# Preparing the first two experts' weights: which engine makes the high and low halves, when, and how the first expert GEMM waits for them

A Trainium2 kernel in raw Bass, reviewed for correctness before it was run.

## The reference

~~~python
import numpy as np
import jax
import jax.numpy as jnp
def _softmax(x, axis=-1):
    return jax.nn.softmax(x, axis=axis)
def _gelu(x):
    return jax.nn.gelu(x, approximate=True)
def _silu(x):
    return jax.nn.silu(x)
def _sigmoid(x):
    return jax.nn.sigmoid(x)
def _layernorm(x, axis=-1, eps=1e-05):
    m = jnp.mean(x, axis=axis, keepdims=True)
    v = jnp.var(x, axis=axis, keepdims=True)
    return (x - m) / jnp.sqrt(v + eps)
def _scatter_add(tgt, idx, src, axis=0):
    return tgt.at[idx].add(src)
def _segment_sum(src, seg, n):
    return jax.ops.segment_sum(src, seg, n)
kernel_name = 'mk_adaln_ffn_d1_seqx_r2_c54201'
def setup_inputs(seed: int=0):
    np.random.seed(seed)
    _w = jnp.asarray
    def _rec_inputs():
        import jax
        import jax.numpy as jnp
        _rk = jax.random.key(seed)
        x = -0.000125 + 0.9999 * jax.random.normal(jax.random.fold_in(_rk, 1), (8, 512, 1024), jnp.float32)
        _lenS = 512 - jax.random.randint(jax.random.fold_in(_rk, 7), (8,), 0, max(1, 512 // 4) + 1, jnp.int32)
        _lenS2 = 512 - jax.random.randint(jax.random.fold_in(_rk, 8), (8,), 0, max(1, 512 // 4) + 1, jnp.int32)
        cond_2048 = 0.000782532 + 0.100527 * jax.random.normal(jax.random.fold_in(_rk, 11), (8, 1024), jnp.float32)
        return (x, cond_2048)
    x, cond_2048 = _rec_inputs()
    def _L0_cond_setup():
        import jax, jax.numpy as jnp
        import numpy as np
        key = jax.random.key(seed)
        k1, k2, k3 = jax.random.split(key, 3)
        B, L, D, K = (4, 2048, 1024, 4)
        x = jax.random.normal(k1, (B, L, D), dtype=jnp.float32)
        w = jax.random.normal(k2, (K, 1, D), dtype=jnp.float32) * 0.1
        b = jax.random.normal(k3, (D,), dtype=jnp.float32) * 0.1
        return {'x': x, 'w': w, 'b': b}
    _L0_cond_all = _L0_cond_setup()
    _L0_cond_in = {k: v for k, v in _L0_cond_all.items() if k in ('b',)}
    del _L0_cond_all
    def _L0_ffn_setup():
        import jax, jax.numpy as jnp
        import numpy as np
        B, S, H, E = (2, 2048, 1024, 8)
        key = jax.random.key(seed)
        k1, k2, k3 = jax.random.split(key, 3)
        x = jax.random.normal(k1, (B, S, H), dtype=jnp.float32)
        w_router = jax.random.normal(k2, (E, H), dtype=jnp.float32) * (1.0 / np.sqrt(H))
        w_experts = jax.random.normal(k3, (E, H, H), dtype=jnp.float32) * (1.0 / np.sqrt(H))
        return {'x': x, 'w_router': w_router, 'w_experts': w_experts}
    _L0_ffn_all = _L0_ffn_setup()
    _L0_ffn_in = {k: v for k, v in _L0_ffn_all.items() if k in ('w_router', 'w_experts')}
    del _L0_ffn_all
    return {'x': x, 'cond_2048': cond_2048, 'L0_cond_b': _L0_cond_in['b'], 'L0_ffn_w_router': _L0_ffn_in['w_router'], 'L0_ffn_w_experts': _L0_ffn_in['w_experts']}
def reference(x, cond_2048, L0_cond_b, L0_ffn_w_router, L0_ffn_w_experts):
    import jax
    import jax.numpy as jnp
    def _L0_cond_ref(x, w, b):
        import jax, jax.numpy as jnp
        import numpy as np
        K = w.shape[0]
        D = x.shape[-1]
        y = jax.lax.conv_general_dilated(x, w, window_strides=(1,), padding=[(K - 1, 0)], feature_group_count=D, dimension_numbers=('NWC', 'WIO', 'NWC'))
        return y + b
    def _L0_ffn_ref(x, w_router, w_experts):
        import jax, jax.numpy as jnp
        import numpy as np
        B, S, H, E = (2, 2048, 1024, 8)
        logits = jnp.einsum('bsh,eh->bse', x, w_router)
        idx = jnp.argmax(logits, axis=-1)
        all_out = jnp.einsum('bsh,efh->bsef', x, w_experts)
        out = jnp.take_along_axis(all_out, idx[:, :, None, None], axis=2)[:, :, 0, :]
        return out
    x = x + _L0_ffn_ref(_L0_cond_ref(x, cond_2048[:, None, :], L0_cond_b), L0_ffn_w_router, L0_ffn_w_experts)
    return x
_drawn_inputs = setup_inputs
def setup_inputs(seed=0):
    import zlib
    import numpy as np
    out = dict(_drawn_inputs(seed))
    spreads = {}
    factors = {}
    for name, (base, spread) in spreads.items():
        noise = np.random.default_rng([zlib.crc32(name.encode()), seed]).standard_normal(out[name].shape)
        drawn = base * np.exp(spread * noise) if base else spread * noise
        out[name] = jnp.asarray(drawn.astype(out[name].dtype))
    for name, factor in factors.items():
        out[name] = (out[name] * factor).astype(out[name].dtype)
    return out
~~~

## The kernel before

This version passed the check below.

~~~python
from contextlib import ExitStack
import numpy as np
import concourse.bass as bass
from concourse import mybir
ALU = mybir.AluOpType
ACT = mybir.ActivationFunctionType
AX = mybir.AxisListType
F32 = mybir.dt.float32
F32R = mybir.dt.float32r
BF16 = mybir.dt.bfloat16
I32 = mybir.dt.int32
U32 = mybir.dt.uint32
P = 128
BATCH, SEQ, H, TAPS, EXPERTS = 8, 512, 1024, 8, 8
TOKENS = BATCH * SEQ
HC = H // P
TILES = TOKENS // P
PAD = TAPS - 1
HALF = 512
GROUP = 2
GROUPS = BATCH // GROUP
TPG = GROUP * SEQ // P
MOST_SLOTS = (TOKENS + EXPERTS * (P - 1)) // P
RING = 2
ROUNDS = -(-MOST_SLOTS // RING)
SLOTS = ROUNDS * RING + 1
HI, LO = 0, 1
WBUFS = 2
RAW = HC
W_SIZE = 2 * HC * H
PE_COUNT = [0, 0, 5, 5, 0, 0, 4, 4]
PE_TAPS = [list(range(n)) for n in PE_COUNT]
ACT_TAP = TAPS - 1
DVE_TAPS = [[k for k in range(TAPS) if k >= n and (n or k != ACT_TAP)] for n in PE_COUNT]
PE_CHUNKS = [c for c in range(HC) if PE_COUNT[c]]
N_PE = len(PE_CHUNKS)
assert N_PE % 2 == 0
DIAG = {ck: n for n, ck in enumerate((c, k) for c in range(HC) for k in PE_TAPS[c])}
LAG = 4
C_IDENT, C_BEFORE, C_ONES, C_IOTA = 0, P, 2 * P, 3 * P
C_FIRST = 4 * P
C_SLOT = C_FIRST + EXPERTS
C_TILE = C_SLOT + SLOTS
C_ROW = C_TILE + TILES
C_SPLIT = C_ROW + 1
C_CARRY = C_SPLIT + TILES
N_CONST = C_CARRY + EXPERTS * TILES
def shape_constants():
    c = np.zeros((P, N_CONST), np.float32)
    c[:, C_IDENT:C_IDENT + P] = np.eye(P)
    c[:, C_BEFORE:C_BEFORE + P] = np.triu(np.ones((P, P)), 1)
    c[:, C_ONES:C_ONES + P] = 1.0
    c[:, C_IOTA:C_IOTA + P] = np.arange(P)
    c[:, C_FIRST:C_FIRST + EXPERTS] = EXPERTS - np.arange(EXPERTS)
    c[:, C_SLOT:C_SLOT + SLOTS] = np.arange(SLOTS)
    c[:, C_TILE:C_TILE + TILES] = np.arange(TILES) + 1
    c[:, C_ROW] = np.arange(P)
    c[:, C_SPLIT:C_SPLIT + TILES] = P * np.arange(TILES)
    c[:, C_CARRY:C_CARRY + EXPERTS * TILES] = (np.arange(EXPERTS * TILES) % TILES > 0)
    return c
def dve_schedule():
    lanes = [[(c, k) for c in range(n, HC, 2) for k in DVE_TAPS[c]] for n in range(2)]
    order, last, done = [], {}, {}
    for n in range(max(map(len, lanes))):
        for lane in lanes:
            if n < len(lane):
                c, k = lane[n]
                order.append((c, k, last.get(c)))
                last[c] = len(order) - 1
                done[c] = len(order)
    return order, done
DVE_ORDER, DVE_DONE = dve_schedule()
DVE_PER_GROUP = len(DVE_ORDER)
def build(nc, x_t, x_rows, conv_w, conv_b, router, experts, consts, out):
    ctx = ExitStack()
    with ctx:
        def sb(name, shape, dt=F32):
            return ctx.enter_context(nc.sbuf_tensor(name, shape, dt))
        def sem(name):
            return ctx.enter_context(nc.semaphore(name))
        y_dram = nc.dram_tensor("y_dram", [TOKENS, H], F32, kind="Internal").ap()
        x_size, y_size = HC * GROUP * (PAD + SEQ), HC * GROUP * SEQ
        w_at = -(-nc.sbuf_base // 32) * 32
        w_all = sb("w_all", [P, max(WBUFS * W_SIZE, (WBUFS - 1) * W_SIZE + x_size + y_size)], F32R)
        assert nc.sbuf_base >= w_at + 4 * WBUFS * W_SIZE
        conv_at = w_at + 4 * (WBUFS - 1) * W_SIZE
        x_sb = nc.alloc_sbuf_tensor_at("x_sb", [P, HC, GROUP, PAD + SEQ], F32, offset=conv_at)
        y_t = nc.alloc_sbuf_tensor_at("y_t", [P, HC, GROUP, SEQ], F32, offset=conv_at + 4 * x_size)
        w_raw = sb("w_raw", [P, RAW, H])
        rows = sb("rows", [P, 2 * RING, H])
        y_row, x_row = rows[:, 0:RING, :], rows[:, RING:2 * RING, :]
        stage = [rows[:, 2 * n:2 * n + 2, :].rearrange("p a n -> p (a n)").rearrange("p (j n) -> p j n", j=TPG)
                 for n in range(2)]
        ys_at = -(-nc.sbuf_base // 32) * 32
        ys = sb("ys", [P, 2, RING, HC, P], F32R)
        assert len(DIAG) * P <= 2 * RING * HC * P and nc.sbuf_base >= ys_at + 4 * 2 * RING * HC * P
        diag = nc.alloc_sbuf_tensor_at("diag", [P, len(DIAG), P], F32, offset=ys_at)
        cst = sb("cst", [P, N_CONST])
        taps = sb("taps", [P, HC, TAPS])
        bias = sb("bias", [P, HC])
        wr = sb("wr", [P, HC, EXPERTS])
        logits = sb("logits", [P, TILES, EXPERTS])
        top = sb("top", [P, TILES])
        pick = sb("pick", [P, TILES, EXPERTS])
        place = sb("place", [P, EXPERTS, TILES])
        chosen = sb("chosen", [P, TILES, EXPERTS], BF16)
        before = sb("before", [P, 2 * P], BF16)
        scan = sb("scan", [P, EXPERTS, TILES])
        small = sb("small", [P, 6, EXPERTS])
        many = sb("many", [P, EXPERTS, TILES])
        pos = sb("pos", [P, TILES])
        pos_i = sb("pos_i", [P, 3, TILES], I32)
        slot_cmp = sb("slot_cmp", [P, SLOTS, EXPERTS])
        slot_f = sb("slot_f", [P, SLOTS])
        slot_expert = sb("slot_expert", [P, SLOTS], I32)
        slot_first = sb("slot_first", [P, SLOTS], I32)
        ids = sb("ids", [P, 4, SLOTS])
        ids_i = sb("ids_i", [P, SLOTS], I32)
        idx = sb("idx", [P, 2, RING], I32)
        last_round = sb("last_round", [P, 3], I32)
        full_rounds = sb("full_rounds", [P, 1], I32)
        w_sb = w_all[:, 0:WBUFS * W_SIZE]
        ident = cst[:, C_IDENT:C_IDENT + P]
        x_flat = x_sb[:, :, :, :].rearrange("p c b s -> p (c b s)")
        nA, nB = TILES * P // 2, TILES * SLOTS
        row_hot = x_flat[:, 0:nA].bitcast(BF16).rearrange("p (t r) -> p t r", t=TILES)
        slot_hot = x_flat[:, nA:nA + nB].bitcast(BF16).rearrange("p (t s) -> p t s", t=TILES)
        slot_eq = x_flat[:, nA + nB:nA + 2 * nB].rearrange("p (t s) -> p t s", t=TILES)
        ps = ctx.enter_context(nc.psum_tensor("ps", [P, 8, HALF], F32))
        conv_ps = [ps[:, 2 * n:2 * n + 2, :] for n in range(2)]
        logit_ps = ps[:, 4, 0:TILES * EXPERTS].rearrange("p (t e) -> p t e", t=TILES)
        rank_ps = ps[:, 0, 0:EXPERTS * TILES]
        total_ps = ps[:, 1, 0:EXPERTS * TILES]
        ids_ps = ps[:, 2, 0:2 * SLOTS]
        turn_ps = [ps[:, 6 + h, :] for h in range(2)]
        turn_both = ps[:, 6:8, :].rearrange("p a n -> p (a n)")
        out_ps = [ps[:, 2 * k:2 * k + 2, :].rearrange("p a n -> p (a n)") for k in range(RING)]
        taps_in = sem("taps_in")
        bias_in = sem("bias_in")
        const_in = sem("const_in")
        router_in = sem("router_in")
        before_ready = sem("before_ready")
        diag_ready = sem("diag_ready")
        pads_zero = sem("pads_zero")
        x_in = [sem(f"x_in{c}") for c in range(HC)]
        conv_mm = sem("conv_mm")
        conv_seed = sem("conv_seed")
        taps_done = sem("taps_done")
        turned = sem("turned")
        turn_copied = sem("turn_copied")
        logit_done = sem("logit_done")
        y_out = [sem(f"y_out{n}") for n in range(2)]
        route_step = sem("route_step")
        chosen_ready = sem("chosen_ready")
        ranked = sem("ranked")
        slot_known = sem("slot_known")
        hot_ready = sem("hot_ready")
        row_hot_ready = sem("row_hot_ready")
        ids_done = sem("ids_done")
        slots_ready = sem("slots_ready")
        ids_ready = sem("ids_ready")
        raw_in = [sem(f"raw_in{n}") for n in range(RAW)]
        w_hi = sem("w_hi")
        w_split = sem("w_split")
        idx_ready = sem("idx_ready")
        dma_allowed = sem("dma_allowed")
        y_got = [sem(f"y_got{n}") for n in range(RING)]
        x_got = [sem(f"x_got{n}") for n in range(RING)]
        ys_turned = sem("ys_turned")
        ys_hi = sem("ys_hi")
        ys_lo = sem("ys_lo")
        gemm_done = sem("gemm_done")
        res_done = sem("res_done")
        row_out = [sem(f"row_out{n}") for n in range(RING)]
        block = ctx.enter_context(nc.Block())
        HOT = 8
        LOW_SECOND = 4
        def pe_units(g, c):
            return g * N_PE + sum(m <= c for m in PE_CHUNKS)
        @block.sync
        def _(sp):
            def load_x(g, c):
                src = x_t[g, c] if isinstance(g, int) else x_t[bass.ds(g, 1), c].rearrange("g p b s -> (g p) b s")
                sp.dma_start(x_sb[:, c, :, PAD:], src).then_inc(x_in[c], 16)
            def load_raw(e, c, first):
                if not first:
                    sp.wait_ge(w_split, e * HC + (c + 1 - RAW))
                src = (experts[e, :, c, :] if isinstance(e, int)
                       else experts[bass.ds(e, 1), :, c, :].rearrange("e p f -> (e p) f"))
                sp.dma_start(w_raw[:, c % RAW, :], src).then_inc(raw_in[c % RAW], 16)
            def store_y(g, m):
                sp.wait_ge(turn_copied, (g * HC + 2 * m + 2) * 2)
                sp.dma_start(y_dram[bass.ds(g * (TPG * P), TPG * P), 2 * m * P:(2 * m + 2) * P]
                             .rearrange("(j p) n -> p j n", p=P), stage[m % 2]).then_inc(y_out[m % 2], 16)
            sp.dma_start(taps[:, :, :], conv_w).then_inc(taps_in, 16)
            load_x(0, 0)
            sp.dma_start(bias[:, :], conv_b).then_inc(bias_in, 16)
            load_x(0, 1)
            sp.dma_start(cst[:, :], consts).then_inc(const_in, 16)
            load_x(0, 2)
            sp.dma_start(wr[:, :, :], router).then_inc(router_in, 16)
            for c in range(3, HC):
                load_x(0, c)
            for c in range(HC):
                load_raw(0, c, True)
            with sp.Fori(0, GROUPS - 1) as g:
                for c in range(HC):
                    sp.wait_ge(taps_done, g * DVE_PER_GROUP + DVE_DONE[c])
                    load_x(g + 1, c)
                    if c % 2 == 1 and c > 2:
                        store_y(g, (c - 3) // 2)
                store_y(g, HC // 2 - 1)
            for m in range(HC // 2):
                store_y(GROUPS - 1, m)
            with sp.Fori(1, EXPERTS) as e:
                for c in range(HC):
                    load_raw(e, c, False)
        @block.scalar
        def _(act):
            act.wait_ge(taps_in, 16)
            act.wait_ge(bias_in, 16)
            act.wait_ge(pads_zero, 1)
            def seed(g, c, first):
                if not first:
                    act.wait_ge(logit_done, (g - 1) * HC + c + 1)
                if PE_COUNT[c]:
                    act.wait_ge(conv_mm, pe_units(g, c))
                    nc.scalar.activation(y_t[:, c, :, :], conv_ps[PE_CHUNKS.index(c) % 2], ACT.Identity,
                                         bias=bias[:, c:c + 1]).then_inc(conv_seed, 1)
                else:
                    act.wait_ge(x_in[c], (g + 1) * 16)
                    nc.scalar.activation(y_t[:, c, :, :], x_sb[:, c, :, ACT_TAP:ACT_TAP + SEQ], ACT.Identity,
                                         bias=bias[:, c:c + 1], scale=taps[:, c, ACT_TAP:ACT_TAP + 1]).then_inc(conv_seed, 1)
            def copy_out(g, c, first):
                for h in range(2):
                    act.wait_ge(turned, (g * HC + c) * 2 + h + 1)
                    if c % 2 == 0 and h == 0 and not (first and c < 4):
                        act.wait_ge(y_out[c // 2 % 2], g * 32 + c // 4 * 16)
                    nc.scalar.copy(stage[c // 2 % 2][:, 4 * h:4 * h + 4, c % 2 * P:(c % 2 + 1) * P],
                                   turn_ps[h].rearrange("p (j n) -> p j n", j=TPG // 2)).then_inc(turn_copied, 1)
            def high(e, buf, c):
                act.wait_ge(raw_in[c % RAW], (e * (HC // RAW) + (c // RAW + 1)) * 16)
                nc.scalar.copy(w_sb[:, bass.ds(buf * W_SIZE + c * H, H)], w_raw[:, c % RAW, :]).then_inc(w_hi, 1)
            for c in range(HC):
                seed(0, c, True)
                if c >= LAG:
                    copy_out(0, c - LAG, True)
            for c in range(HC):
                high(0, 0, c)
            with act.Fori(1, GROUPS) as g:
                for c in range(HC):
                    seed(g, c, False)
                    copy_out(g - (c < LAG), (c - LAG) % HC, False)
            for c in range(LAG, HC):
                copy_out(GROUPS - 1, c, False)
            act.wait_ge(ids_ready, 1)
            for c in range(HC):
                high(1, 1, c)
            act.wait_ge(slots_ready, 1)
            def slot(i, k, first):
                t = i * RING + k
                act.wait_ge(ys_turned, t + 1)
                if not first:
                    act.wait_ge(gemm_done, i * RING + (k + 1 - RING))
                nc.scalar.copy(ys[:, HI, k, :, :].rearrange("p c s -> p (c s)"), turn_both).then_inc(ys_hi, 1)
                if first and k == 0:
                    return
                new = act.value_load(slot_first[0:1, bass.ds(t - 1, 1)], min_val=0, max_val=1)
                with act.If(new == 1):
                    e = act.value_load(slot_expert[0:1, bass.ds(t - 1, 1)], min_val=1, max_val=EXPERTS - 2)
                    act.wait_ge(gemm_done, t - 1)
                    for c in range(HC):
                        high(e + 1, (e + 1) % WBUFS, c)
            for k in range(RING):
                slot(0, k, True)
            last = act.value_load(last_round[0:1, 2:3], min_val=0, max_val=ROUNDS - 1)
            with act.Fori(1, ROUNDS) as i:
                with act.If(i < last + 1):
                    for k in range(RING):
                        slot(i, k, False)
        @block.vector
        def _(dve):
            nc.vector.memset(x_sb[:, :, :, 0:PAD], 0.0).then_inc(pads_zero, 1)
            dve.wait_ge(taps_in, 16)
            dve.wait_ge(pads_zero, 1)
            with dve.Fori(0, GROUPS) as g:
                for c, k, before in DVE_ORDER:
                    if before is None:
                        dve.wait_ge(x_in[c], (g + 1) * 16)
                        dve.wait_ge(conv_seed, g * HC + c + 1)
                    else:
                        dve.wait_ge(taps_done, g * DVE_PER_GROUP + before + 1)
                    y = y_t[:, c, :, :]
                    nc.vector.scalar_tensor_tensor(out=y, in0=x_sb[:, c, :, k:k + SEQ], scalar=taps[:, c, k:k + 1],
                                                   in1=y, op0=ALU.mult, op1=ALU.add).then_inc(taps_done, 1)
            def low(e, buf, c):
                dve.wait_ge(w_hi, e * HC + c + 1)
                nc.vector.tensor_tensor(w_sb[:, bass.ds(buf * W_SIZE + (HC + c) * H, H)], w_raw[:, c % RAW, :],
                                        w_sb[:, bass.ds(buf * W_SIZE + c * H, H)].bitcast(F32), ALU.subtract
                                        ).then_inc(w_split, 1)
            steps = [0]
            def step(ins):
                steps[0] += 1
                ins.then_inc(route_step, 1)
                dve.wait_ge(route_step, steps[0])
            def per_token(a):
                return a.unsqueeze(2).to_broadcast([P, TILES, EXPERTS])
            def per_tile(a):
                return a.unsqueeze(1).to_broadcast([P, TILES, EXPERTS])
            dve.wait_ge(logit_done, GROUPS * HC)
            step(nc.vector.tensor_copy(logits[:, :, :], logit_ps))
            step(nc.vector.tensor_reduce(top[:, :], logits[:, :, :], AX.X, ALU.max))
            step(nc.vector.tensor_tensor(pick[:, :, :], logits[:, :, :], per_token(top[:, :]), ALU.is_equal))
            step(nc.vector.tensor_tensor(pick[:, :, :], pick[:, :, :], per_tile(cst[:, C_FIRST:C_FIRST + EXPERTS]), ALU.mult))
            step(nc.vector.tensor_reduce(top[:, :], pick[:, :, :], AX.X, ALU.max))
            step(nc.vector.tensor_scalar(top[:, :], top[:, :], 1.0, None, ALU.max))
            nc.vector.tensor_tensor(chosen[:, :, :], per_token(top[:, :]), per_tile(cst[:, C_FIRST:C_FIRST + EXPERTS]),
                                    ALU.is_equal).then_inc(chosen_ready, 1)
            dve.wait_ge(ranked, 1)
            flat = scan[:, :, :].rearrange("p e t -> p (e t)")
            step(nc.vector.tensor_tensor_scan(flat, cst[:, C_CARRY:C_CARRY + EXPERTS * TILES], total_ps, 0.0, ALU.mult, ALU.add))
            step(nc.vector.tensor_tensor(many[:, :, :], scan[:, :, TILES - 1].unsqueeze(2).to_broadcast([P, EXPERTS, TILES]),
                                         cst[:, C_SPLIT:C_SPLIT + TILES].unsqueeze(1).to_broadcast([P, EXPERTS, TILES]),
                                         ALU.is_gt))
            step(nc.vector.tensor_reduce(small[:, 2, :], many[:, :, :], AX.X, ALU.add))
            step(nc.vector.tensor_scalar(small[:, 2, :], small[:, 2, :], 1.0, None, ALU.max))
            end, start = small[:, 0, :], small[:, 3, :]
            step(nc.vector.tensor_tensor_scan(end, cst[:, C_ONES:C_ONES + EXPERTS], small[:, 2, :], 0.0, ALU.mult, ALU.add))
            step(nc.vector.tensor_tensor(start, end, small[:, 2, :], ALU.subtract))
            step(nc.vector.scalar_tensor_tensor(out=place[:, :, :], in0=start.unsqueeze(2).to_broadcast([P, EXPERTS, TILES]),
                                                scalar=float(P), in1=scan[:, :, :], op0=ALU.mult, op1=ALU.add))
            step(nc.vector.tensor_tensor(place[:, :, :].rearrange("p e t -> p (e t)"), rank_ps,
                                         place[:, :, :].rearrange("p e t -> p (e t)"), ALU.add))
            step(nc.vector.tensor_tensor(pick[:, :, :], place[:, :, :].rearrange("p e t -> p t e"), chosen[:, :, :], ALU.mult))
            step(nc.vector.tensor_reduce(pos[:, :], pick[:, :, :], AX.X, ALU.add))
            step(nc.vector.tensor_copy(pos_i[:, 0, :], pos[:, :]))
            step(nc.vector.tensor_scalar(pos_i[:, 1, :], pos_i[:, 0, :], P - 1, None, ALU.bitwise_and))
            step(nc.vector.tensor_scalar(pos_i[:, 2, :], pos_i[:, 0, :], 7, None, ALU.logical_shift_right))
            nc.vector.tensor_tensor(slot_eq, pos_i[:, 2, :].unsqueeze(2).to_broadcast([P, TILES, SLOTS]),
                                    cst[:, C_SLOT:C_SLOT + SLOTS].unsqueeze(1).to_broadcast([P, TILES, SLOTS]),
                                    ALU.is_equal).then_inc(slot_known, 1)
            dve.wait_ge(slot_known, 1)
            nc.vector.tensor_scalar(slot_hot[:, :, 0:SLOTS], slot_eq, cst[:, C_ROW:C_ROW + 1], None, ALU.mult
                                    ).then_inc(hot_ready, 1)
            for t in range(0, TILES, HOT):
                nc.vector.tensor_tensor(row_hot[:, t:t + HOT, :], pos_i[:, 1, t:t + HOT].unsqueeze(2).to_broadcast([P, HOT, P]),
                                        cst[:, C_IOTA:C_IOTA + P].unsqueeze(1).to_broadcast([P, HOT, P]), ALU.is_equal
                                        ).then_inc(row_hot_ready, 1)
            dve.wait_ge(ids_done, 1)
            step(nc.vector.tensor_copy(ids[:, 0:2, :].rearrange("p a s -> p (a s)"), ids_ps))
            step(nc.vector.tensor_scalar(ids[:, 2, :], ids[:, 1, :], 0.5, float(2 * TOKENS), ALU.is_lt, ALU.mult))
            step(nc.vector.scalar_tensor_tensor(out=ids[:, 3, :], in0=ids[:, 1, :], scalar=float(P), in1=ids[:, 0, :],
                                                op0=ALU.mult, op1=ALU.add))
            nc.vector.scalar_tensor_tensor(out=ids_i[:, :], in0=ids[:, 3, :], scalar=float(-P), in1=ids[:, 2, :],
                                           op0=ALU.add, op1=ALU.add).then_inc(ids_ready, 1)
            def per_slot(a, n):
                return a.unsqueeze(1).to_broadcast([P, SLOTS, n])
            def slots(n):
                return cst[:, C_SLOT:C_SLOT + SLOTS].unsqueeze(2).to_broadcast([P, SLOTS, n])
            step(nc.vector.tensor_tensor(slot_cmp[:, :, :], slots(EXPERTS), per_slot(end, EXPERTS), ALU.is_ge))
            step(nc.vector.tensor_reduce(slot_f[:, :], slot_cmp[:, :, :], AX.X, ALU.add))
            step(nc.vector.tensor_scalar(slot_expert[:, :], slot_f[:, :], float(EXPERTS - 1), None, ALU.min))
            step(nc.vector.tensor_tensor(slot_cmp[:, :, 0:EXPERTS - 2], slots(EXPERTS - 2),
                                         per_slot(start[:, 1:EXPERTS - 1], EXPERTS - 2), ALU.is_equal))
            step(nc.vector.tensor_reduce(slot_f[:, :], slot_cmp[:, :, 0:EXPERTS - 2], AX.X, ALU.add))
            step(nc.vector.tensor_copy(slot_first[:, :], slot_f[:, :]))
            step(nc.vector.tensor_copy(last_round[:, 0:1], end[:, EXPERTS - 1:EXPERTS]))
            step(nc.vector.tensor_scalar(last_round[:, 1:2], last_round[:, 0:1], -1.0, None, ALU.add))
            step(nc.vector.tensor_scalar(full_rounds[:, :], last_round[:, 0:1], RING.bit_length() - 1, None,
                                         ALU.logical_shift_right))
            nc.vector.tensor_scalar(last_round[:, 2:3], last_round[:, 1:2], RING.bit_length() - 1, None, ALU.logical_shift_right
                                    ).then_inc(slots_ready, 1)
            for c in range(LOW_SECOND):
                low(1, 1, c)
            dve.wait_ge(slots_ready, 1)
            def residual(i, k):
                dve.wait_ge(gemm_done, i * RING + k + 1)
                dve.wait_ge(x_got[k], (i + 1) * 16)
                nc.vector.tensor_tensor(x_row[:, k, :], out_ps[k], x_row[:, k, :], ALU.add).then_inc(res_done, 1)
            def slot(i, k, first):
                t = i * RING + k
                dve.wait_ge(ys_hi, t + 1)
                nc.vector.tensor_tensor(ys[:, LO, k, :, :].rearrange("p c s -> p (c s)"), turn_both,
                                        ys[:, HI, k, :, :].rearrange("p c s -> p (c s)").bitcast(F32), ALU.subtract
                                        ).then_inc(ys_lo, 1)
                if first and k == 0:
                    for c in range(LOW_SECOND, HC):
                        low(1, 1, c)
                    return
                if not first:
                    residual(i - 1, k)
                new = dve.value_load(slot_first[0:1, bass.ds(t - 1, 1)], min_val=0, max_val=1)
                with dve.If(new == 1):
                    e = dve.value_load(slot_expert[0:1, bass.ds(t - 1, 1)], min_val=1, max_val=EXPERTS - 2)
                    for c in range(HC):
                        low(e + 1, (e + 1) % WBUFS, c)
            for k in range(RING):
                slot(0, k, True)
            last = dve.value_load(last_round[0:1, 2:3], min_val=0, max_val=ROUNDS - 1)
            full = dve.value_load(full_rounds[0:1, 0:1], min_val=0, max_val=ROUNDS)
            with dve.Fori(1, ROUNDS) as i:
                with dve.If(i < last + 1):
                    for k in range(RING):
                        slot(i, k, False)
            residual(last, 0)
            with dve.If(last < full):
                residual(last, 1)
        @block.tensor
        def _(pe):
            pe.wait_ge(const_in, 16)
            pe.wait_ge(router_in, 16)
            pe.wait_ge(pads_zero, 1)
            def conv(g, c, first):
                n = PE_CHUNKS.index(c)
                if first:
                    pe.wait_ge(diag_ready, 1 + DIAG[c, PE_TAPS[c][-1]])
                pe.wait_ge(x_in[c], (g + 1) * 16)
                if not (first and n < 2):
                    back = PE_CHUNKS[n - 2 if n >= 2 else N_PE - 1 - (N_PE - 1 - n) % 2]
                    pe.wait_ge(conv_seed, (g if n >= 2 else g - 1) * HC + back + 1)
                for b in range(GROUP):
                    for k in PE_TAPS[c]:
                        mm = nc.tensor.matmul(conv_ps[n % 2][:, b, :], diag[:, DIAG[c, k], :], x_sb[:, c, b, k:k + SEQ],
                                              start=(k == PE_TAPS[c][0]), stop=(k == PE_TAPS[c][-1]))
                mm.then_inc(conv_mm, 1)
            def add_logits(g, c):
                pe.wait_ge(taps_done, g * DVE_PER_GROUP + DVE_DONE[c])
                y = y_t[:, c, :, :].rearrange("p b s -> p (b s)")
                for j in range(TPG):
                    mm = nc.tensor.matmul(ps[:, 4, bass.ds((g * TPG + j) * EXPERTS, EXPERTS)], y[:, j * P:(j + 1) * P],
                                          wr[:, c, :], start=(c == 0 and j == 0), stop=(c == HC - 1 and j == TPG - 1),
                                          skip_group_check=True)
                mm.then_inc(logit_done, 1)
            def turn_y(g, c, first):
                y = y_t[:, c, :, :].rearrange("p b s -> p (b s)")
                for h in range(2):
                    if not (first and c == 0):
                        pe.wait_ge(turn_copied, (g * HC + c) * 2 + h - 1)
                    for q in range(TPG // 2):
                        j = h * (TPG // 2) + q
                        tr = nc.tensor.transpose(turn_ps[h][:, q * P:(q + 1) * P], y[:, j * P:(j + 1) * P], ident)
                    tr.then_inc(turned, 1)
            for c in range(HC):
                if PE_COUNT[c]:
                    conv(0, c, True)
                if c >= LAG:
                    add_logits(0, c - LAG)
                    turn_y(0, c - LAG, True)
            with pe.Fori(1, GROUPS) as g:
                for c in range(HC):
                    if PE_COUNT[c]:
                        conv(g, c, False)
                    add_logits(g - (c < LAG), (c - LAG) % HC)
                    turn_y(g - (c < LAG), (c - LAG) % HC, False)
            for c in range(LAG, HC):
                add_logits(GROUPS - 1, c)
            for c in range(LAG, HC - 1):
                turn_y(GROUPS - 1, c, False)
            pe.wait_ge(chosen_ready, 1)
            hot = chosen[:, :, :].rearrange("p t e -> p e t")
            pe.wait_ge(before_ready, 2)
            nc.tensor.matmul(total_ps, before[:, P:], hot, start=True, stop=True)
            nc.tensor.matmul(rank_ps, before[:, 0:P], hot, start=True, stop=True).then_inc(ranked, 1)
            turn_y(GROUPS - 1, HC - 1, False)
            pe.wait_ge(hot_ready, 2)
            for t in range(TILES):
                if t % HOT == 0:
                    pe.wait_ge(row_hot_ready, t // HOT + 1)
                mm = nc.tensor.matmul(ids_ps, row_hot[:, t, :], slot_hot[:, t, :], start=(t == 0), stop=(t == TILES - 1))
            mm.then_inc(ids_done, 1)
            def turn(i, k, first):
                pe.wait_ge(y_got[k], (i + 1) * 16)
                if not first:
                    pe.wait_ge(ys_lo, i * RING + k)
                for c in range(HC):
                    tr = nc.tensor.transpose(turn_ps[c // 4][:, c % 4 * P:(c % 4 + 1) * P],
                                             y_row[:, k, c * P:(c + 1) * P], ident)
                tr.then_inc(ys_turned, 1)
            def gemm(i, k, first):
                e = pe.value_load(slot_expert[0:1, bass.ds(i * RING + k, 1)], min_val=0, max_val=EXPERTS - 1)
                pe.wait_ge(ys_lo, i * RING + k + 1)
                pe.wait_ge(w_split, (e + 1) * HC)
                if not first:
                    pe.wait_ge(res_done, i * RING + (k + 1 - RING))
                at = (e % WBUFS) * W_SIZE
                for c in range(HC):
                    for a, b in ((HI, HI), (HI, LO), (LO, HI)):
                        for f in range(2):
                            mm = nc.tensor.matmul(out_ps[k][:, f * HALF:(f + 1) * HALF], ys[:, a, k, c, :],
                                                  w_sb[:, bass.ds(at + ((b * HC + c) * H + f * HALF), HALF)],
                                                  start=(c == 0 and (a, b) == (HI, HI)),
                                                  stop=(c == HC - 1 and (a, b) == (LO, HI)))
                mm.then_inc(gemm_done, 1)
            pe.wait_ge(slots_ready, 1)
            turn(0, 0, True)
            for k in range(RING):
                turn((k + 1) // RING, (k + 1) % RING, False)
                gemm(0, k, True)
            last = pe.value_load(last_round[0:1, 2:3], min_val=0, max_val=ROUNDS - 1)
            full = pe.value_load(full_rounds[0:1, 0:1], min_val=0, max_val=ROUNDS)
            with pe.Fori(1, ROUNDS) as i:
                with pe.If(i < last + 1):
                    turn(i, 1, False)
                    gemm(i, 0, False)
                    with pe.If(i < full):
                        turn(i + 1, 0, False)
                        gemm(i, 1, False)
        @block.gpsimd
        def _(pool):
            last_token = pool.alloc_register("last_token")
            pool.wait_ge(const_in, 16)
            pool.wait_ge(taps_in, 16)
            for (c, k), n in DIAG.items():
                nc.gpsimd.tensor_scalar(diag[:, n, :], ident, taps[:, c, k:k + 1], None, ALU.mult).then_inc(diag_ready, 1)
            nc.gpsimd.tensor_tensor(before[:, 0:P], cst[:, C_BEFORE:C_BEFORE + P], cst[:, C_ONES:C_ONES + P], ALU.subtract
                                    ).then_inc(before_ready, 1)
            nc.gpsimd.tensor_copy(before[:, P:], cst[:, C_ONES:C_ONES + P]).then_inc(before_ready, 1)
            for c in range(HC):
                pool.wait_ge(w_hi, c + 1)
                nc.gpsimd.tensor_tensor(w_sb[:, (HC + c) * H:(HC + c + 1) * H], w_raw[:, c, :],
                                        w_sb[:, c * H:(c + 1) * H].bitcast(F32), ALU.subtract).then_inc(w_split, 1)
            pool.wait_ge(slot_known, 1)
            nc.gpsimd.tensor_tensor(slot_hot[:, :, SLOTS:], slot_eq,
                                    cst[:, C_TILE:C_TILE + TILES].unsqueeze(2).to_broadcast([P, TILES, SLOTS]),
                                    ALU.mult).then_inc(hot_ready, 1)
            def look_up(n, t, k, nth):
                nc.gpsimd.tensor_copy(idx[:, n, k:k + 1], ids_i[:, bass.ds(t, 1)]).then_inc(idx_ready, 1)
                pool.wait_ge(idx_ready, nth)
                pool.sem_inc(dma_allowed, 1)
                return bass.IndirectOffsetOnAxis(ap=idx[:, n, k:k + 1].bitcast(U32), axis=0)
            def gather_y(i, k, first):
                t = i * RING + k
                if not first:
                    pool.wait_ge(ys_turned, t + (1 - RING))
                    pool.sem_inc(dma_allowed, 1)
                nth = t + 1 + (t - 1) if not (first and k == 0) else 1
                at = look_up(0, t, k, nth)
                nc.gpsimd.indirect_dma_start(y_row[:, k, :], None, y_dram, at, bounds_check=last_token,
                                             oob_is_err=False).then_inc(y_got[k], 16)
            def gather_x(i, k, first):
                t = i * RING + k
                if not first:
                    pool.wait_ge(row_out[k], i * 16)
                    pool.sem_inc(dma_allowed, 1)
                at = look_up(1, t, k, (t + 2) + (t + 1))
                nc.gpsimd.indirect_dma_start(x_row[:, k, :], None, x_rows, at, bounds_check=last_token,
                                             oob_is_err=False).then_inc(x_got[k], 16)
            def scatter(i, k):
                pool.wait_ge(res_done, i * RING + k + 1)
                pool.sem_inc(dma_allowed, 1)
                at = bass.IndirectOffsetOnAxis(ap=idx[:, 1, k:k + 1].bitcast(U32), axis=0)
                nc.gpsimd.indirect_dma_start(out, at, x_row[:, k, :], None, bounds_check=last_token,
                                             oob_is_err=False).then_inc(row_out[k], 16)
            pool.reg_mov(last_token, TOKENS - 1)
            for n in range(2):
                pool.wait_ge(y_out[n], 16 * GROUPS * HC // 4)
            pool.wait_ge(ids_ready, 1)
            gather_y(0, 0, True)
            gather_y(0, 1, True)
            gather_x(0, 0, True)
            gather_y(1, 0, False)
            gather_x(0, 1, True)
            pool.wait_ge(slots_ready, 1)
            last = pool.value_load(last_round[0:1, 2:3], min_val=0, max_val=ROUNDS - 1)
            full = pool.value_load(full_rounds[0:1, 0:1], min_val=0, max_val=ROUNDS)
            with pool.Fori(1, ROUNDS) as i:
                with pool.If(i < last + 1):
                    for k in range(RING):
                        gather_y(i + (k + 1) // RING, (k + 1) % RING, False)
                        scatter(i - 1, k)
                        gather_x(i, k, False)
            scatter(last, 0)
            with pool.If(last < full):
                scatter(last, 1)
            pool.wait_ge(row_out[0], (last + 1) * 16)
            pool.wait_ge(row_out[1], full * 16)
def kernel(x, cond_2048, L0_cond_b, L0_ffn_w_router, L0_ffn_w_experts):
    import numpy as _np
    import concourse.bacc as _bacc
    from concourse import mybir as _mybir
    from concourse.bass_utils import run_bass_kernel_spmd as _run
    x = _np.asarray(x)
    arrays = {
        "x_t": x.reshape(GROUPS, GROUP, SEQ, HC, P).transpose(0, 3, 4, 1, 2),
        "x_rows": x.reshape(TOKENS, H),
        "conv_w": _np.asarray(cond_2048).reshape(TAPS, HC, P).transpose(2, 1, 0),
        "conv_b": _np.asarray(L0_cond_b).reshape(HC, P).transpose(1, 0),
        "router": _np.asarray(L0_ffn_w_router).reshape(EXPERTS, HC, P).transpose(2, 1, 0),
        "experts": _np.asarray(L0_ffn_w_experts).reshape(EXPERTS, H, HC, P).transpose(0, 3, 2, 1),
        "consts": shape_constants(),
    }
    arrays = {k: _np.ascontiguousarray(v) for k, v in arrays.items()}
    nc = _bacc.Bacc("TRN2", target_bir_lowering=False, num_devices=1)
    args = [nc.dram_tensor(k, v.shape, _mybir.dt.from_np(v.dtype), kind="ExternalInput").ap() for k, v in arrays.items()]
    out = nc.dram_tensor("out", (TOKENS, H), _mybir.dt.float32, kind="ExternalOutput").ap()
    build(nc, *args, out)
    r = _run(nc, [arrays], core_ids=[0])
    return r.results[0]["out"].reshape(BATCH, SEQ, H)
~~~

## The change

The change takes expert 0's low-half subtraction off GpSimd and gives it to VectorE, spread through the routing phase where VectorE would otherwise wait. ScalarE makes expert 0's high halves only after the convolution loop, so they do not delay that loop. Expert 1's high halves are split around the first slot and its low halves all come after that slot's subtraction, so the first row block is split sooner. The first GEMM waits for expert 0's weights chunk by chunk instead of for all eight.

~~~diff
--- before.py
+++ after.py
@@ -173,9 +173,10 @@
         res_done = sem("res_done")
         row_out = [sem(f"row_out{n}") for n in range(RING)]
         block = ctx.enter_context(nc.Block())
         HOT = 8
-        LOW_SECOND = 4
+        LOW_FIRST = 4
+        HIGH_SECOND = 4
         def pe_units(g, c):
             return g * N_PE + sum(m <= c for m in PE_CHUNKS)
         @block.sync
         def _(sp):
@@ -244,18 +245,18 @@
             for c in range(HC):
                 seed(0, c, True)
                 if c >= LAG:
                     copy_out(0, c - LAG, True)
-            for c in range(HC):
-                high(0, 0, c)
             with act.Fori(1, GROUPS) as g:
                 for c in range(HC):
                     seed(g, c, False)
                     copy_out(g - (c < LAG), (c - LAG) % HC, False)
+            for c in range(HC):
+                high(0, 0, c)
             for c in range(LAG, HC):
                 copy_out(GROUPS - 1, c, False)
             act.wait_ge(ids_ready, 1)
-            for c in range(HC):
+            for c in range(HIGH_SECOND):
                 high(1, 1, c)
             act.wait_ge(slots_ready, 1)
             def slot(i, k, first):
                 t = i * RING + k
@@ -263,8 +264,11 @@
                 if not first:
                     act.wait_ge(gemm_done, i * RING + (k + 1 - RING))
                 nc.scalar.copy(ys[:, HI, k, :, :].rearrange("p c s -> p (c s)"), turn_both).then_inc(ys_hi, 1)
                 if first and k == 0:
+                    for c in range(HIGH_SECOND, HC):
+                        high(1, 1, c)
+                if first:
                     return
                 new = act.value_load(slot_first[0:1, bass.ds(t - 1, 1)], min_val=0, max_val=1)
                 with act.If(new == 1):
                     e = act.value_load(slot_expert[0:1, bass.ds(t - 1, 1)], min_val=1, max_val=EXPERTS - 2)
@@ -297,8 +301,10 @@
                 dve.wait_ge(w_hi, e * HC + c + 1)
                 nc.vector.tensor_tensor(w_sb[:, bass.ds(buf * W_SIZE + (HC + c) * H, H)], w_raw[:, c % RAW, :],
                                         w_sb[:, bass.ds(buf * W_SIZE + c * H, H)].bitcast(F32), ALU.subtract
                                         ).then_inc(w_split, 1)
+            for c in range(LOW_FIRST):
+                low(0, 0, c)
             steps = [0]
             def step(ins):
                 steps[0] += 1
                 ins.then_inc(route_step, 1)
@@ -345,8 +351,9 @@
             for t in range(0, TILES, HOT):
                 nc.vector.tensor_tensor(row_hot[:, t:t + HOT, :], pos_i[:, 1, t:t + HOT].unsqueeze(2).to_broadcast([P, HOT, P]),
                                         cst[:, C_IOTA:C_IOTA + P].unsqueeze(1).to_broadcast([P, HOT, P]), ALU.is_equal
                                         ).then_inc(row_hot_ready, 1)
+            low(0, 0, LOW_FIRST)
             dve.wait_ge(ids_done, 1)
             step(nc.vector.tensor_copy(ids[:, 0:2, :].rearrange("p a s -> p (a s)"), ids_ps))
             step(nc.vector.tensor_scalar(ids[:, 2, :], ids[:, 1, :], 0.5, float(2 * TOKENS), ALU.is_lt, ALU.mult))
             step(nc.vector.scalar_tensor_tensor(out=ids[:, 3, :], in0=ids[:, 1, :], scalar=float(P), in1=ids[:, 0, :],
@@ -369,10 +376,9 @@
             step(nc.vector.tensor_scalar(full_rounds[:, :], last_round[:, 0:1], RING.bit_length() - 1, None,
                                          ALU.logical_shift_right))
             nc.vector.tensor_scalar(last_round[:, 2:3], last_round[:, 1:2], RING.bit_length() - 1, None, ALU.logical_shift_right
                                     ).then_inc(slots_ready, 1)
-            for c in range(LOW_SECOND):
-                low(1, 1, c)
+            low(0, 0, LOW_FIRST + 1)
             dve.wait_ge(slots_ready, 1)
             def residual(i, k):
                 dve.wait_ge(gemm_done, i * RING + k + 1)
                 dve.wait_ge(x_got[k], (i + 1) * 16)
@@ -383,13 +389,15 @@
                 nc.vector.tensor_tensor(ys[:, LO, k, :, :].rearrange("p c s -> p (c s)"), turn_both,
                                         ys[:, HI, k, :, :].rearrange("p c s -> p (c s)").bitcast(F32), ALU.subtract
                                         ).then_inc(ys_lo, 1)
                 if first and k == 0:
-                    for c in range(LOW_SECOND, HC):
+                    for c in range(LOW_FIRST + 2, HC):
+                        low(0, 0, c)
+                    for c in range(HC):
                         low(1, 1, c)
+                if first:
                     return
-                if not first:
-                    residual(i - 1, k)
+                residual(i - 1, k)
                 new = dve.value_load(slot_first[0:1, bass.ds(t - 1, 1)], min_val=0, max_val=1)
                 with dve.If(new == 1):
                     e = dve.value_load(slot_expert[0:1, bass.ds(t - 1, 1)], min_val=1, max_val=EXPERTS - 2)
                     for c in range(HC):
@@ -478,13 +486,16 @@
                 tr.then_inc(ys_turned, 1)
             def gemm(i, k, first):
                 e = pe.value_load(slot_expert[0:1, bass.ds(i * RING + k, 1)], min_val=0, max_val=EXPERTS - 1)
                 pe.wait_ge(ys_lo, i * RING + k + 1)
-                pe.wait_ge(w_split, (e + 1) * HC)
+                if not (first and k == 0):
+                    pe.wait_ge(w_split, (e + 1) * HC)
                 if not first:
                     pe.wait_ge(res_done, i * RING + (k + 1 - RING))
                 at = (e % WBUFS) * W_SIZE
                 for c in range(HC):
+                    if first and k == 0:
+                        pe.wait_ge(w_split, c + 1)
                     for a, b in ((HI, HI), (HI, LO), (LO, HI)):
                         for f in range(2):
                             mm = nc.tensor.matmul(out_ps[k][:, f * HALF:(f + 1) * HALF], ys[:, a, k, c, :],
                                                   w_sb[:, bass.ds(at + ((b * HC + c) * H + f * HALF), HALF)],
@@ -514,12 +525,8 @@
                 nc.gpsimd.tensor_scalar(diag[:, n, :], ident, taps[:, c, k:k + 1], None, ALU.mult).then_inc(diag_ready, 1)
             nc.gpsimd.tensor_tensor(before[:, 0:P], cst[:, C_BEFORE:C_BEFORE + P], cst[:, C_ONES:C_ONES + P], ALU.subtract
                                     ).then_inc(before_ready, 1)
             nc.gpsimd.tensor_copy(before[:, P:], cst[:, C_ONES:C_ONES + P]).then_inc(before_ready, 1)
-            for c in range(HC):
-                pool.wait_ge(w_hi, c + 1)
-                nc.gpsimd.tensor_tensor(w_sb[:, (HC + c) * H:(HC + c + 1) * H], w_raw[:, c, :],
-                                        w_sb[:, c * H:(c + 1) * H].bitcast(F32), ALU.subtract).then_inc(w_split, 1)
             pool.wait_ge(slot_known, 1)
             nc.gpsimd.tensor_tensor(slot_hot[:, :, SLOTS:], slot_eq,
                                     cst[:, C_TILE:C_TILE + TILES].unsqueeze(2).to_broadcast([P, TILES, SLOTS]),
                                     ALU.mult).then_inc(hot_ready, 1)
~~~

## The check

The check is the build for the chip, then a run in the instruction-level simulator with its race detector on. The run must end, and the outputs must be finite and agree with the reference within bounds. The ways it can end:

A. it passes
B. a data race: two accesses to the same memory (SBUF, PSUM or DRAM) that nothing orders, a PSUM bank conflict among them
C. a semaphore race: a wait that different increments can meet, or an increment or clear that is not ordered with a wait and can change what the wait sees
D. deadlock or hang: instructions wait on each other for ever, whether the build finds the cycle, the simulator stops, or the run times out
E. NaN or inf turns up in an output or on the way
F. wrong values: finite, but they differ from the reference by more than the check allows
G. a read of memory that was never written or still holds another tile's data, or an access out of bounds
H. the build refuses the kernel: no space, an operand or instruction that the hardware rules do not allow, or a check of the builder such as low-precision accumulation
I. the chip stops the program with an error

## The review, before the run

**`w_split` counts (most at risk).** VectorE is now the only engine that raises it.
- The order is `low(0,0,0..3)`, then chunk 4 (`LOW_FIRST`), chunk 5 (`LOW_FIRST + 1`), then chunks 6 and 7 in `slot(0,0)`, then `low(1,1,0..7)`. Each chunk appears once and in order, so value c+1 means expert 0 chunk c is done and 16 means expert 1 is done.
- The first GEMM's `pe.wait_ge(w_split, c + 1)` therefore covers the low half of chunk c. It also covers the high half, because `low` waited for `w_hi` at `e * HC + c + 1`.
- That GEMM needs expert 0. `end` is a running sum of values clamped to at least 1, so `slot_expert[0]` is 0.
- Later GEMMs keep the full wait `(e + 1) * HC`.

**`w_hi` counts.** ScalarE raises it 8 times for expert 0, then 4 and 4 for expert 1. VectorE waits for 1..8 and 9..16, so the numbers match.

**`w_raw` reuse.** `load_raw(1, c)` waits for `w_split >= c + 1`, which is `low(0,0,c)` itself. Both readers of that chunk have finished by then. `load_raw(2, c)` waits for 9+c, which is `low(1,1,c)`.

**Deadlock.** The likely cycle runs through ScalarE, SP and VectorE.
- `high(1,1,0..3)` needs raw loads that need `w_split` 1..4. Those are produced before routing begins and need only `w_hi` 1..4.
- SP reaches these loads after `store_y(GROUPS-1, 3)`, which needs the last `copy_out`. That needs `turn_y(3,7)`, behind `chosen_ready`, and none of these depends on expert 1.
- `high(1,1,4..7)` needs `w_split` 5..8. Values 7 and 8 come in VectorE's `slot(0,0)` after `ys_hi >= 1`, and ScalarE raises `ys_hi` before those highs.
- VectorE then blocks in `low(1,1,4..7)` until ScalarE finishes, and ScalarE is not waiting for anything later from VectorE.
- PE's `turn(0,1)` needs `ys_lo >= 1`, raised before all these lows. No cycle is left.

**Dropped branch in `slot(0,1)`.** The old code tested `slot_first[0]`. Starts of experts 1..6 are at least 1, so that flag is always 0 and returning early loses nothing. `residual` was already skipped for the first round.

**Buffer 1 over `x_sb` and `y_t`.**
- High halves fill elements 0..8191, over `row_hot`, `slot_hot` and `slot_eq` (0..4671). Both groups of highs still follow `act.wait_ge(ids_ready, 1)`, which is after the ids matmuls and both writers of `slot_hot`.
- Low halves fill 8192..16383, over the tail of `x_sb` and over `y_t`. They now run later than before, after VectorE's `ids_done` wait. PE's last read of `y_t`, in `turn_y(3,7)`, precedes those ids matmuls.

**Buffer 0.** It does not touch the convolution arrays, so `high(0,0,c)` and `low(0,0,c)` may run at the new times. Expert 2 reuses it only after `gemm_done >= t - 1`.

**What GpSimd lost.** Its removed `w_hi` waits ordered nothing else. `slot_hot` is guarded by `slot_known`, the gathers by `y_out` and `ids_ready`, and the scatter by `res_done`.

**PSUM.** GEMM 0 writes banks 0 and 1, whose routing readers finished before `slots_ready`. Banks 6 and 7 keep the chain `ys_turned`, `ys_hi`, `ys_lo`. Added waits inside an accumulation group do not change its start or stop flags.

**Routing steps.** `low` does not touch `route_step`, so the `steps` count holds. VectorE still waits for `slots_ready` before using those results.

**Numerics and build.** The subtraction has the same fp32 inputs and the same F32R output. VectorE already used this form for later experts. Every use of `LOW_SECOND` is gone and no tensor grows.

The place that deserves least trust is the three-engine hand-off in `slot(0,0)`. The counts above close it.

A 0.93, B 0.02, C 0.01, D 0.02, E 0.002, F 0.008, G 0.004, H 0.004, I 0.002

Forecast: A

## The result

The version passed the check.

## An earlier try

An earlier version of this change deadlocked:

~~~text
DeadlockException: Deadlock detected!
simulate(): machine quiescent with 35 timeline(s) still parked — deadlock:
  core 0 I-1147: parked on SemWait { wait: SyncWait { sync_type: semaphore, id: 149, ant_name: Some("ys_hi"), wait_mode: sem_ge_imm, wait_value: Some(1), wait_reg: None }, receive_overhead_ns: 7 }
  core 0 I-1149: parked on DeviceAcquire { device: Engine { engine: DVE, component: WAIT_STAGE }, role: OTHER, parts: DeviceParts { mask: 65535, mode: 0 } }
  core 0 I-1151: parked on DeviceAcquire { device: Engine { engine: DVE, component: WAIT_STAGE }, role: OTHER, parts: DeviceParts { mask: 65535, mode: 0 } }
  core 0 I-1153: parked on DeviceAcquire { device: Engine { engine: DVE, component: WAIT_STAGE }, role: OTHER, parts: DeviceParts { mask: 65535, mode: 0 } }
  core 0 I-1155: parked on DeviceAcquire { device: Engine { engine: DVE, component: WAIT_STAGE }, role: OTHER, parts: DeviceParts { mask: 65535, mode: 0 } }
  core 0 I-1157: parked on DeviceAcquire { device: Engine { engine: DVE, component: WAIT_STAGE }, role: OTHER, parts: DeviceParts { mask: 65535, mode: 0 } }
[cut]
~~~

From that version to this one:

~~~diff
--- before.py
+++ after.py
@@ -175,6 +175,7 @@
         block = ctx.enter_context(nc.Block())
         HOT = 8
         LOW_FIRST = 4
+        HIGH_SECOND = 4
         def pe_units(g, c):
             return g * N_PE + sum(m <= c for m in PE_CHUNKS)
         @block.sync
@@ -254,7 +255,7 @@
             for c in range(LAG, HC):
                 copy_out(GROUPS - 1, c, False)
             act.wait_ge(ids_ready, 1)
-            for c in range(HC):
+            for c in range(HIGH_SECOND):
                 high(1, 1, c)
             act.wait_ge(slots_ready, 1)
             def slot(i, k, first):
@@ -264,6 +265,9 @@
                     act.wait_ge(gemm_done, i * RING + (k + 1 - RING))
                 nc.scalar.copy(ys[:, HI, k, :, :].rearrange("p c s -> p (c s)"), turn_both).then_inc(ys_hi, 1)
                 if first and k == 0:
+                    for c in range(HIGH_SECOND, HC):
+                        high(1, 1, c)
+                if first:
                     return
                 new = act.value_load(slot_first[0:1, bass.ds(t - 1, 1)], min_val=0, max_val=1)
                 with act.If(new == 1):
@@ -390,9 +394,9 @@
                         low(0, 0, c)
                     for c in range(HC):
                         low(1, 1, c)
+                if first:
                     return
-                if not first:
-                    residual(i - 1, k)
+                residual(i - 1, k)
                 new = dve.value_load(slot_first[0:1, bass.ds(t - 1, 1)], min_val=0, max_val=1)
                 with dve.If(new == 1):
                     e = dve.value_load(slot_expert[0:1, bass.ds(t - 1, 1)], min_val=1, max_val=EXPERTS - 2)
~~~

## Which parts matter

Each of these was run through the same check:

- the change without its part at lines 487 to 521 (from `for a, b in ((HI, HI), (HI, LO), (LO, HI)):`) of the kernel before: failed with a data race ("RaceCondition: Single-core race (core 0) / WRITE(w_all) without proper synchronization with prior op WRITE(w_all) which is Pool instruction #26, but this WRITE is only synchronized with Pool instructions through #23. / Prior Instruction I-3303 :  PL TensorTensor wait:S[w_hi]>=1 out=[dt.float32r@w_all_set+8192:[[32880, 128], [1, 1024]]] in=[dt.float32@w_raw_set:[[8192, 128], [1, 1024]], dt.float32@w_all_set:[[32880, 128], [1, 1024]]] op=AluOpType.subtract  update:S[w_split]++1")

## Why

**The hand-off between ScalarE, SP and VectorE at the first slot.** This is the riskiest place, and the earlier try failed here.

In that try the code order was as follows.
- ScalarE ran all eight `high(1, 1, c)` first. Only then, in `slot(0, 0)`, did it make the copy that raises `ys_hi`.
- SP loads expert 1's chunk c behind `sp.wait_ge(w_split, e * HC + (c + 1 - RAW))`. With `RAW = HC = 8` and e = 1, this is `w_split >= c + 1`.
- VectorE issued expert 0's lows 0 to 5 before its `slot(0, 0)`. Inside it came `dve.wait_ge(ys_hi, t + 1)`, then the subtraction, then lows 6 and 7.

By the code, ScalarE therefore waited at `high(1, 1, 6)` for raw chunk 6. SP waited for `w_split >= 7`. VectorE, which would raise 7, waited for `ys_hi >= 1`, which ScalarE raises only after that high. The message shows the VectorE link, a wait on `ys_hi` for value 1, with later work queued on the same engine. The lines printed show no ScalarE or SP wait, so those two links come from reading.

The passing version runs only `for c in range(HIGH_SECOND):` before the slot. Those four highs need `w_split` 1 to 4, which VectorE raises before routing. The other four follow the copy that raises `ys_hi`, so VectorE gets past its wait and makes lows 6 and 7. The other edits between the two versions lie after the blocked point, so by the code they did not cure it. By the same count `HIGH_SECOND` could be up to 6 and would close the cycle at 7 (not run).

**One writer for expert 0's low halves.** VectorE's `low(0, 0, c)` and the removed GpSimd loop write the same elements, `(HC + c) * H` onward in buffer 0, and both raise `w_split`.

The run with a part left out kept the GpSimd loop. It failed with a race on `w_all`: the prior write is GpSimd's TensorTensor at element 8192, waiting `w_hi` for 1. That is the loop's c = 0, since (8 + 0) * 1024 = 8192. The quoted text does not name the other write. The code has VectorE's `low(0, 0, 0)` there, and again expert 2's low in the same buffer. The loop had to go together with the new lows.

With one writer in program order, `w_split` equal to c + 1 means chunk c of expert 0, and 16 means expert 1 is complete.

**The first GEMM.** It skips `pe.wait_ge(w_split, (e + 1) * HC)` and waits `pe.wait_ge(w_split, c + 1)` in each chunk. This covers both halves, because each low first waited `dve.wait_ge(w_hi, e * HC + c + 1)`. The constants fit only expert 0. Slot 0 is always expert 0, since each expert's slot count is clamped to at least 1. The run above dropped these waits along with keeping the GpSimd loop, so it does not show what their absence alone would do (not run).

**Buffer 1 over `x_sb` and `y_t`.** Both groups of highs stay behind `act.wait_ge(ids_ready, 1)`. The lows come after VectorE's `dve.wait_ge(ids_done, 1)`. PE's last read of `y_t`, `turn_y(GROUPS - 1, HC - 1, False)`, precedes the ids matmuls that raise `ids_done`. The highs lie over `x_sb`: moving one of highs 0 to 4 above the `ids_ready` wait would leave it unordered with reads of the routing arrays kept there (not run).

**The early return for `slot(0, 1)`.** It skips a test of `slot_first[0]`. The starts of experts 1 to 6 are at least 1, so that flag is always 0.

The evidence does not show whether the new placement is faster.

## On a chip

No run on a chip is shown, and neither is any gain in speed. The SBUF page of the Trainium skill says a VectorE instruction with two SBUF inputs contends with GpSimd instructions that read SBUF; the moved subtractions are of that kind, so how they overlap GpSimd's remaining work is open. By the code their inputs all start at partition 0.

## The review in hindsight

The forecast was right. The deciding step was: "Values 7 and 8 come in VectorE's `slot(0,0)` after `ys_hi >= 1`, and ScalarE raises `ys_hi` before those highs." That is the point on which the earlier try deadlocked, and the review tied it to actual semaphore values rather than to the look of the split.

It also put the least trust in "the three-engine hand-off in `slot(0,0)`", where that try had stopped.

The statement that "VectorE is now the only engine that raises it" is what the run with the GpSimd loop kept bears on: with two writers the detector reported a race on `w_all`. The review's range for the first GEMM, expert 0 by the clamp, holds by the code. No real flaw was found in its counts.

## What to carry to other kernels

When work moves from one engine's queue to another's, write out each queue in order and give every wait the number it needs and the instruction that raises it; an increment placed behind a wait that cannot be met until that increment has happened closes a cycle, as in the earlier try. Follow the chain through the DMA queue too, since a buffer's release there can be the middle link. When a writer is moved, check that the old one is gone: left in place here, it raced with another write, by the code the new one.
